# Retention layer, causal attention layer and gated mixture of experts, eight batches

A Trainium2 kernel in raw Bass, and a series of changes to it. Each change is traced through the code, then its result is given.

The kernel pipelines eight batches through `for it in range(FIRST, LAST)`: in iteration `it`, `lead` serves batch `it + 2`, the retention masks and `before` serve batch `it + 1`, and the experts serve batch `it - 2`. The attention exponents follow `scores_at`: steps 0 to 15 finish groups 2 and 3 of batch `it - 1`, and steps 16 to 31 start groups 0 and 1 of batch `it`; `WEIGH_AT` places seven of the eight matching `weigh` visits of each batch. TensorE fills score banks and three rotating `side` PSUM banks, ScalarE takes exponentials and copies, VectorE takes maxima and normalises, Pool masks and adds, and SP issues the DMAs. The value buffer `v2x` has three slots holding eight values and a one per head, so each `weigh` yields both numerators and softmax sums. Counting semaphores, most of them scaled per batch by `count`, order everything.

## The inputs

The reference program's inputs, by name, type and shape:

~~~text
L0_attn_x: float32 [8, 512, 128]
L0_attn_Wq: float32 [128, 128]
L0_attn_Wk: float32 [128, 128]
L0_attn_Wv: float32 [128, 128]
L0_attn_Wo: float32 [128, 128]
L0_attn_gn_weight: float32 [128]
L0_attn_gn_bias: float32 [128]
L0_ffn_n1_w: float32 [128]
L0_ffn_n2_w: float32 [128]
L0_ffn_wq: float32 [128, 128]
L0_ffn_wk: float32 [128, 128]
L0_ffn_wv: float32 [128, 128]
L0_ffn_wo: float32 [128, 128]
L0_ffn_qn_w: float32 [8]
L0_ffn_kn_w: float32 [8]
L0_ffn_gate_w: float32 [4, 128]
L0_ffn_e0_up: float32 [256, 128]
L0_ffn_e0_down: float32 [128, 256]
L0_ffn_e1_w1: float32 [256, 128]
L0_ffn_e1_w2: float32 [256, 128]
L0_ffn_e1_down: float32 [128, 256]
L0_ffn_e2_l1: float32 [256, 128]
L0_ffn_e2_l2: float32 [256, 256]
L0_ffn_e2_l3: float32 [256, 256]
L0_ffn_e2_l4: float32 [128, 256]
L0_ffn_e3_down: float32 [128, 128]
L0_ffn_e3_up: float32 [256, 128]
L0_ffn_e3_out: float32 [128, 256]
~~~

## The kernel

This version passes the check below. Parts that the changes do not touch are left out, as marked.

~~~python
import numpy as np
from contextlib import ExitStack
import concourse.bass as bass
from concourse import mybir
B, T, C = 8, 512, 128
H, D = 16, 8
NT = T // 128
G, J = 4, 4
SW = 32
SHIFT = 3 * D
PERM = np.array([D * (J * g + j) + d for j in range(J) for d in range(D) for g in range(G)])
M0 = 32
CM = C - M0
E = 4
HID = 256
EPS_LN, EPS_RMS = 1e-5, 1.1920929e-07
NEG = -1e30
FMAX = float(np.finfo(np.float32).max)
RSQRT_SEED = 0x5F3759DF
PROJECTION = ("t_id", "w_qkv1")
ROTATION = ("t_cos", "t_sin", "t_state", "t_g128")
NH = J // 2
CH = C
GK = NT * NH
LAG = 2 * GK
FIRST, LAST = -2, B + 2
WEIGH_AT = {5: (-1, 2, 0), 9: (-1, 2, 1), 13: (-1, 3, 0), 17: (-1, 3, 1), 21: (0, 0, 0), 25: (0, 0, 1), 29: (0, 1, 0)}
MT_AT = {1: (-1, 3), 9: (0, 0), 17: (0, 1), 25: (0, 2)}
NF = 8
SIDE_UNITS = {
# ... lines 31 to 58 left out
FILLED = []
# ... lines 60 to 62 left out
UNIT = {u: i for i, u in enumerate(FILLED)}
def tables():
# ... lines 65 to 71 left out
    dq = gam[None, :] ** loc[:, None] / np.sqrt(D)
    dk = gam[None, :] ** (-loc[:, None].astype(np.float64))
    cos, sin = np.cos(ang), np.sin(ang) * sign
    lay = lambda d, a: (d[:, :, None] * a[:, None, :]).reshape(T, C)[:, PERM]
    cosd = np.concatenate([lay(dq, cos), lay(dk, cos)], 1).reshape(NT, 128, 2 * C).transpose(1, 0, 2)
    sind = np.concatenate([lay(dq, sin), lay(dk, sin)], 1).reshape(NT, 128, 2 * C).transpose(1, 0, 2)
    g128 = np.repeat(gam ** 128, D)
    same = np.arange(C)[:, None] // D == np.arange(C)[None, :] // D
    r = np.arange(128)
    eye = np.eye(128, dtype=f)
    neg = np.where(r[None, :] > r[:, None], NEG, 0.0).astype(f)
    return {
        "t_cos": np.ascontiguousarray(cosd.reshape(128, -1)).astype(f),
        "t_sin": np.ascontiguousarray(sind.reshape(128, -1)).astype(f),
        "t_state": (same * g128[:, None])[PERM].astype(f),
        "t_g128": g128[PERM][:, None].astype(f),
        "t_dsel": ((r[:, None] % SW) // G == np.arange(D)[None, :]).astype(f),
        "t_centre": (np.eye(C) - same / D).astype(f),
        "t_tri": (r[:, None] <= r[None, :]).astype(f),
        "t_idq": np.tile(eye.reshape(4, SW, 128).transpose(1, 0, 2).reshape(SW, -1), (4, 1)),
        "t_ngq": np.tile(neg.reshape(4, SW, 128).transpose(1, 0, 2).reshape(SW, -1), (4, 1)),
        "t_id": np.eye(128, dtype=f),
        "t_first": np.tile((np.arange(E)[None, :] < np.arange(E)[:, None]).astype(f).reshape(1, E * E), (128, 1)),
    }
def build(nc, A):
    f32, f32r, bf16, i32 = mybir.dt.float32, mybir.dt.float32r, mybir.dt.bfloat16, mybir.dt.int32
    ALU, ACT, AX = mybir.AluOpType, mybir.ActivationFunctionType, mybir.AxisListType
    ctx = ExitStack()
    with ctx:
        def sb(name, shape, dt=f32):
            return ctx.enter_context(nc.sbuf_tensor(name, shape, dt))
        def pb(name, shape):
            return ctx.enter_context(nc.psum_tensor(name, shape, f32))
        def sem(name):
            return ctx.enter_context(nc.semaphore(name))
        mb = pb("maxima", [128, 2, 512])
        eb = pb("scores", [128, 2, 512])
        po = pb("outs", [128, 512])
        px = [pb(f"side{i}", [128, 512]) for i in range(3)]
        ww = {}
        for name, ap in A.items():
            if name.startswith(("w_", "t_")) and name not in ("t_idq", "t_ngq"):
                ww[name] = sb("sb_" + name, list(ap.shape))
        w1, wo1, w2, wo2 = (ww[n] for n in ("w_qkv1", "w_o1", "w_qkv2", "w_o2"))
        ident, tri, centre = ww["t_id"], ww["t_tri"], ww["t_centre"]
        cos_t = ww["t_cos"][:].rearrange("p (t c) -> p t c", t=NT)
        sin_t = ww["t_sin"][:].rearrange("p (t c) -> p t c", t=NT)
        w1p = sb("w1p", [128, 2 * C])
        w2p = sb("w2p", [128, 2 * C])
        idq = sb("idq", [128, J, 128], bf16)
        ngq = sb("ngq", [128, J, 128], bf16)
        wsel = sb("wsel", [128, 3, D])
        wqk = sb("wqk", [128, 1])
        x_in = sb("x_in", [128, 2, NT, C])
        xn = sb("xn", [128, NT, C])
        xnT = sb("xnT", [128, T])
        chT = sb("chT", [128, T])
        nat = sb("nat", [128, NT, C])
        o1 = sb("o1", [128, NT, C])
        x1 = sb("x1", [128, 3, NT, C])
        z = sb("z", [128, 3, NT, C])
        v1x = sb("v1x", [128, NT, H * SW + 3 * D])
        v2x = sb("v2x", [128, 3, NT, H * SW + 2 * D])
        qs1 = sb("qs1", [128, G, T], f32r)
        ks1 = sb("ks1", [128, G, T], f32r)
        qs = sb("qs", [128, 2, G, T], f32r)
        ks = sb("ks", [128, 2, G, T], f32r)
        state = sb("state", [128, 3, C])
        qT = sb("qT", [128, T])
        p = sb("p", [128, J * 128 * (4 + 3 + 2 + 1)])
        PE_AT = [0, 2048, 3584, 4608, 5120]
        p2 = [p[:, PE_AT[kt]:PE_AT[kt + 1]].rearrange("p (j n) -> p j n", j=J) for kt in range(NT)]
        p1 = p[:, 0:2 * J * T].rearrange("p (a j n) -> p a j n", a=2, j=J)
        oT = sb("oT", [128, 2, T])
        nat2 = sb("nat2", [128, NT, C])
        aoT = xnT
        xfT = sb("xfT", [128, T])
        yout = sb("yout", [128, NT, C])
        weighted = sb("weighted", [128, NT, E, CM])
        hA = sb("hA", [128, 2, T])
        hB = sb("hB", [128, 2, T])
        h0 = sb("h0", [128, 2, T])
        h1 = sb("h1", [128, 2, T])
        h3 = sb("h3", [128, 2, T])
        h3a = h0[:, 0, :]
        sil = hB
        halved = lambda ap: ap[:].rearrange("p a (b c) -> p (a b) c", b=2)
# ... lines 159 to 177 left out
        def counted(name, gain=1):
            s = sem(name)
            gains[s] = gain
            return s
# ... lines 182 to 250 left out
        def count(s, b, n):
            return b * gains[s] + n
        def on(b):
            return 0 <= b < B
        def bc(ap, n):
            return ap.unsqueeze(len(ap.shape)).broadcast_to(list(ap.shape) + [n])
        SIDE_READ = {"N20": (n2_read, 1), "N21": (n2_read, 2), "AO": (aoT_ready, 1), "WO2": (y_ready, 1), "XF": (xfT_ready, 1),
# ... lines 258 to 270 left out
        def scores_at(it, k):
            g, i = (2 + k // GK) % G, k % GK
            return (it - 1 if k < LAG else it), g, i // NH, i % NH
        def pieces(ap, blocks=NT):
            return ap.rearrange("p (t c) -> p t c", t=blocks)
        block = ctx.enter_context(nc.Block())
        @block.tensor
        def _(pe):
            def side(name, b):
                n = UNIT[name, b]
                if n >= len(px):
                    prev, pb_ = FILLED[n - len(px)]
                    s, c = SIDE_READ[prev]
                    pe.wait_ge(s, count(s, pb_, c))
                return px[n % len(px)]
            def transposed(dst, src):
                for t in range(NT):
                    last = nc.tensor.transpose(dst[:, t * 128:(t + 1) * 128], src(t), ident[:])
                last.then_inc(side_filled, 1)
            def maxima(b, k):
                g, qt, hp = k // GK, k % GK // NH, k % NH
                if k == 0:
                    pe.wait_ge(spread2_q, count(spread2_q, b, 12 * 16))
                    pe.wait_ge(spread2_k, count(spread2_k, b, 12 * 16))
                if count(max_read, b, k) > 0:
                    pe.wait_ge(max_read, count(max_read, b, k))
                n = 128 * qt
                for i in range(2):
                    rows = slice(SW * (2 * hp + i), SW * (2 * hp + i) + SHIFT)
                    nc.tensor.matmul(mb[:, i, 0:n + 128], qs[rows, b % 2, g, n:n + 128], ks[rows, b % 2, g, 0:n + 128],
                                     start=True, stop=False, skip_group_check=True)
                for r in range(J):
                    for i in range(2):
                        rows = slice(SW * (2 * hp + i), SW * (2 * hp + i) + SW)
                        last = nc.tensor.matmul(mb[:, i, n + SW * r:n + 128], idq[rows, r, :], ngq[rows, r, SW * r:128],
                                                start=False, stop=r == J - 1, skip_group_check=True)
                last.then_inc(m_filled, 1)
            def exponents(it, k):
                b, g, kt, hp = scores_at(it, k)
                if not on(b):
                    return
                i8 = GK * g + NH * kt + hp
                if i8 % GK == 0:
                    pe.wait_ge(shift_ready[g], count(shift_ready[g], b, J * 16))
                if count(exp_done, b, i8) > 0:
                    pe.wait_ge(exp_done, count(exp_done, b, i8))
                n = T - 128 * kt
                for i in range(2):
                    rows = slice(SW * (2 * hp + i), SW * (2 * hp + i) + SHIFT + 1)
                    last = nc.tensor.matmul(eb[:, i, 0:n], ks[rows, b % 2, g, 128 * kt:128 * kt + 128],
                                            qs[rows, b % 2, g, 128 * kt:T], start=True, stop=True)
                last.then_inc(e_filled, 1)
            def weigh(b, g, half):
                if not on(b):
# ... lines 325 to 328 left out
                        pe.wait_ge(oT_ready, count(oT_ready, b, x))
                    if x == 1 and on(b + 2):
                        pe.wait_ge(outT_ready, count(outT_ready, b + 2, 1))
                units = GK * g + 2 * NH * (half + 1)
                pe.wait_ge(exp_done, count(exp_done, b, units))
                pe.wait_ge(exp_masked, count(exp_masked, b, units))
                for kt in (2 * half, 2 * half + 1):
                    for j in range(J):
                        at = SW * (J * g + j) + (2 * D, 0)[a]
                        last = nc.tensor.matmul(po[SW * j:SW * j + SW, 128 * kt:T], v2x[:, b % 3, kt, at:at + SW],
                                                p2[kt][:, j, :], start=a == 0 and kt == 0, stop=a == 1 and kt == NT - 1,
                                                skip_group_check=True)
                last.then_inc(weighed, 1)
            def maxima_transposed(b, g):
                dst = side(f"MT{g}", b)
                pe.wait_ge(max_read, count(max_read, b, GK * (g + 1)))
                nc.tensor.transpose(dst[0:J * NT, 0:128], mneg[:, g].rearrange("p j t -> p (j t)"), ident[:])\
                    .then_inc(side_filled, 1)
            def retained_scores(b, t):
                if t == 0:
                    pe.wait_ge(spread1_q, count(spread1_q, b, 12 * 16))
                    pe.wait_ge(spread1_k, count(spread1_k, b, 12 * 16))
                at = slice(128 * t, 128 * t + 128)
                for j in range(J):
                    dst = side(f"SC{t}{j}", b)
                    rows = slice(SW * j, SW * j + SHIFT)
                    for g in range(G):
                        last = nc.tensor.matmul(dst[:, 128 * g:128 * g + 128], ks1[rows, g, at], qs1[rows, g, at],
                                                start=True, stop=True)
                    last.then_inc(side_filled, 1)
            def retain(b, t):
                at = slice(128 * t, 128 * t + 128)
# ... lines 361 to 369 left out
                for j in range(J):
                    for g in range(G):
                        w = SHIFT + SW * (J * g + j) - D * j
                        last = nc.tensor.matmul(po[SW * g:SW * g + SW, at], v1x[:, t, w:w + SW],
                                                p1[:, t % 2, j, 128 * g:128 * g + 128], start=t == 0 and j == 0, stop=j == J - 1,
                                                skip_group_check=True)
                last.then_inc(retained, 1)
            def output(dst, src, w, n):
                for t in range(NT):
                    last = nc.tensor.matmul(dst[:, t * n:(t + 1) * n], src[:, t * 128:(t + 1) * 128], w[:], start=True, stop=True)
                last.then_inc(side_filled, 1)
            def qkv(name, b, t, src, wp, w):
                dst, at = side(name, b), slice(128 * t, 128 * t + 128)
                nc.tensor.matmul(dst[:, 0:2 * C], src[:, at], wp[:], start=True, stop=True)
                nc.tensor.matmul(dst[:, 2 * C:3 * C], src[:, at], w[:, 2 * C:3 * C], start=True, stop=True)\
                    .then_inc(side_filled, 1)
            def up(name, b, w, m, src, blocks=1):
                dst = side(name, b)
                n = w.shape[-1] // blocks
                for k in range(blocks):
                    last = nc.tensor.matmul(dst[:, :], w[:, k * n + m * 128:k * n + (m + 1) * 128], src(k),
                                            start=k == 0, stop=k == blocks - 1)
                last.then_inc(side_filled, 1)
# ... lines 393 to 470 left out
            def tail(b, s):
                if s == 20:
                    for x in range(2):
                        dst = side(f"N2{x}", b)
                        pe.wait_ge(oT_ready, count(oT_ready, b, x + 1))
                        transposed(dst, lambda t: oT[:, x, t * 128:(t + 1) * 128])
                if s == 22:
                    dst = side("AO", b)
                    pe.wait_ge(n2_read, count(n2_read, b, 2))
                    transposed(dst, lambda t: nat2[:, t, :])
                if s == 23:
                    dst = side("WO2", b)
                    pe.wait_ge(aoT_ready, count(aoT_ready, b, 1))
                    output(dst, aoT, wo2, CM)
                if s == 27:
                    dst = side("XF", b)
                    pe.wait_ge(xf_ready, count(xf_ready, b, 1))
                    transposed(dst, lambda t: nat2[:, t, :])
                if s == 28:
                    dst = side("GATE", b)
                    pe.wait_ge(xfT_ready, count(xfT_ready, b, 1))
                    output(dst, xfT, ww["w_gate"], E)
# ... lines 493 to 533 left out
        def _(act):
            A_ = nc.scalar.activation
            def side(name, b):
                act.wait_ge(side_filled, UNIT[name, b] + 1)
                return px[UNIT[name, b] % len(px)]
            def exponents(it, k):
                b, g, kt, hp = scores_at(it, k)
                if not on(b):
                    return
                i8 = GK * g + NH * kt + hp
                act.wait_ge(e_filled, count(e_filled, b, i8 + 1))
                if hp == 0:
                    visits = count(weighed, b, 2 * g - 2 + (1 if kt < 2 else 2))
                    if visits > 0:
                        act.wait_ge(weighed, visits)
                    if g == 2 and on(b + 2):
                        act.wait_ge(retained, count(retained, b + 2, NT))
                n = T - 128 * kt
                A_(p2[kt][:, 2 * hp:2 * hp + 2, :], eb[:, :, 0:n], ACT.Exp, scale=float(D) ** -0.5).then_inc(exp_done, 1)
            def unmasked(b, t, j):
                src = side(f"SC{t}{j}", b)
                if j == 1:
                    if on(b - 2):
                        act.wait_ge(weighed, count(weighed, b - 2, 3 + min(t, 1)))
                    if t >= 2:
                        act.wait_ge(retained, count(retained, b, t - 1))
                A_(p1[:, t % 2, j], src[:, :], ACT.Copy).then_inc(p1_copied, 1)
            def hidden(name, b, dst, func):
                src = side(name, b)
                A_(dst, src[:, :], func).then_inc(h_ready, 1)
            def experts(b, place):
                if place in (0, 1):
                    hidden(f"G{place}", b, sil[:, place, :], ACT.Silu)
                if place == 2:
                    if on(b + 3):
                        act.wait_ge(state_read, count(state_read, b + 3, 1))
                    hidden("L10", b, hA[:, 0, :], ACT.Gelu)
                    hidden("L11", b, hA[:, 1, :], ACT.Gelu)
                    if on(b + 3):
                        act.wait_ge(spread1_q, count(spread1_q, b + 3, 12 * 16))
                        act.wait_ge(spread1_k, count(spread1_k, b + 3, 12 * 16))
                    elif on(b + 2):
                        act.wait_ge(spread2_q, count(spread2_q, b + 2, 12 * 16))
                        act.wait_ge(spread2_k, count(spread2_k, b + 2, 12 * 16))
                    hidden("D3", b, h3a, ACT.Gelu)
                if place == 3:
                    act.wait_ge(h1_ready, count(h1_ready, b, 2))
                    hidden("L20", b, hB[:, 0, :], ACT.Gelu)
                    hidden("L21", b, hB[:, 1, :], ACT.Gelu)
                if place == 4:
                    hidden("U30", b, h3[:, 0, :], ACT.Gelu)
                    hidden("U31", b, h3[:, 1, :], ACT.Gelu)
                if place == 5:
# ... lines 587 to 591 left out
            def down(b, t):
                src = side(f"DN{t}", b)
                if t == 0:
                    act.wait_ge(wts_ready, count(wts_ready, b, 1))
                    if b:
                        act.wait_ge(out_ready, count(out_ready, b, 0))
                for e in range(E):
                    i = A_(weighted[:, t, e, :], src[:, e * CM:(e + 1) * CM], ACT.Copy, scale=wts[:, t, e:e + 1])
                i.then_inc(down_read, 1)
            def before(b, s):
                if s == 0:
                    act.wait_ge(retained, count(retained, b, NT))
                    A_(chT[:, :], po[:, :], ACT.Copy).then_inc(outT_ready, 1)
                if s == 1:
                    src = side("N1", b)
                    A_(o1[:].rearrange("p t c -> p (t c)"), src[:, :], ACT.Copy)
                    A_(hB[:, 0, :], src[:, :], ACT.Square).then_inc(o1_squared, 1)
                if s == 5:
                    src = side("ON", b)
                    A_(chT[:, :], src[:, :], ACT.Identity, scale=ww["w_gn"][:, 0:1], bias=ww["w_gn"][:, 1:2])\
                        .then_inc(onT_ready, 1)
                if s == 10:
                    src = side("H", b)
                    A_(chT[:, :], src[:, :], ACT.Copy, scale=ww["w_n12"][:, 0:1]).then_inc(hT_ready, 1)
                if s in (11, 12):
                    for t in (0, 1) if s == 11 else (2, 3):
                        src = side(f"Q2{t}", b)
                        A_(raw[:, t, :], src[:, 0:2 * C], ACT.Copy)
                        values = v2x[:, b % 3, t, 2 * D:2 * D + H * SW].rearrange("p (h s) -> p h s", s=SW)[:, :, 0:D]
                        A_(values, src[:, 2 * C:3 * C].rearrange("p (h d) -> p h d", d=D), ACT.Copy).then_inc(raw2_ready, 1)
                if s == 18:
                    src = side("TQ2", b)
                    A_(qhl[:, 0, :].bitcast(f32r), src[:, :], ACT.Copy, scale=wqk[:, 0:1]).then_inc(high2_ready, 1)
                    src = side("TK2", b)
                    A_(khl[:, 0, :].bitcast(f32r), src[:, :], ACT.Copy).then_inc(high2_ready, 1)
            def lead(b, s):
                if s == 13:
                    src = side("XN", b)
                    A_(xnT[:, :], src[:, :], ACT.Copy).then_inc(xnT_ready, 1)
                if s in (19, 20):
                    for t in (0, 1) if s == 19 else (2, 3):
                        src = side(f"Q1{t}", b)
                        A_(raw[:, t, :], src[:, 0:2 * C], ACT.Copy)
                        values = v1x[:, t, SHIFT:SHIFT + H * SW].rearrange("p (h s) -> p h s", s=SW)[:, :, 0:D]
                        A_(values, src[:, 2 * C:3 * C].rearrange("p (h d) -> p h d", d=D), ACT.Copy).then_inc(raw1_ready, 1)
                if s == 25:
                    src = side("TQ1", b)
                    if on(b - 1):
                        act.wait_ge(spread2_q, count(spread2_q, b - 1, 12 * 16))
                        act.wait_ge(spread2_k, count(spread2_k, b - 1, 12 * 16))
                    A_(qT[:, :], src[:, :], ACT.Copy).then_inc(qT_ready, 1)
                    A_(qhl[:, 0, :].bitcast(f32r), src[:, :], ACT.Copy).then_inc(high1_ready, 1)
                    src = side("TK1", b)
                    A_(khl[:, 0, :].bitcast(f32r), src[:, :], ACT.Copy).then_inc(high1_ready, 1)
            def tail(b, s):
                if s == 22:
                    src = side("AO", b)
                    A_(aoT[:, :], src[:, :], ACT.Copy).then_inc(aoT_ready, 1)
                if s == 24:
                    act.wait_ge(y_ready, count(y_ready, b, 1))
                    if b:
                        act.wait_ge(out_ready, count(out_ready, b, 0))
                    for t in range(NT):
                        i = A_(weighted[:, t, 0:2, 0:C // 2], z[:, b % 3, t, :].rearrange("p (e c) -> p e c", e=2), ACT.Square, accum_out=gsum[:, t:t + 1])
                    i.then_inc(ysq_ready, 1)
                if s == 27:
                    src = side("XF", b)
                    A_(xfT[:, :], src[:, :], ACT.Copy, scale=ww["w_n12"][:, 1:2]).then_inc(xfT_ready, 1)
                if s == 30:
                    act.wait_ge(logits_ready, count(logits_ready, b, 1))
                    A_(gl[:, 3], gl[:, 2], ACT.Exp).then_inc(gexp_ready, 1)
            def maxima_transposed(b, g):
                src = side(f"MT{g}", b)
                if b:
                    act.wait_ge(shift_ready[g], count(shift_ready[g], b, 0))
                A_(mT[0:J * NT, g, :], src[0:J * NT, 0:128], ACT.Copy).then_inc(mT_ready, 1)
            act.wait_ge(rotation_loaded, 16 * len(ROTATION))
            act.wait_ge(pool_cleared, 1)
            for it in range(FIRST, LAST):
                if it == FIRST + 1:
                    act.wait_ge(consts_made, 1)
                    act.wait_ge(loaded, 16 * (len(ww) + 7 - len(PROJECTION + ROTATION)))
                for place in range(NF):
                    if place in (0, 3, 5) and on(it + 1):
# ... lines 676 to 697 left out
        def _(dve):
            V = nc.vector
            done = [0]
            def step(ins):
                ins.then_inc(dve_step, 1)
                done[0] += 1
                dve.wait_ge(dve_step, done[0])
            def side(name, b):
                dve.wait_ge(side_filled, UNIT[name, b] + 1)
                return px[UNIT[name, b] % len(px)]
            def rsqrt(name):
                v, i, y, t = (a[:] for a in scratch[name])
                step(V.tensor_scalar(i, v.bitcast(i32), 1, None, ALU.logical_shift_right))
                step(V.tensor_scalar(y.bitcast(i32), i, -1, RSQRT_SEED, ALU.mult, ALU.add))
                for _ in range(3):
                    step(V.tensor_tensor(t, y, y, ALU.mult))
                    step(V.scalar_tensor_tensor(t, t, -0.5, v, ALU.mult, ALU.mult))
                    step(V.scalar_tensor_tensor(y, t, 1.5, y, ALU.add, ALU.mult))
            def moments(src, n):
                for t in range(NT):
                    i = V.bn_stats(stats[:, n, t, :], src[:, t, :])
                step(i)
                for t in range(NT):
                    i = V.bn_aggr(mv[:, n, t, :], stats[:, n, t, :])
                step(i)
            def maxima(b, k):
                g, qt, hp = k // GK, k % GK // NH, k % NH
                dve.wait_ge(m_filled, count(m_filled, b, k + 1))
                if k % GK == 0 and b:
                    dve.wait_ge(mT_ready, count(mT_ready, b - 1, g + 1))
                V.tensor_reduce(mneg[:, g, 2 * hp:2 * hp + 2, qt], mb[:, :, 0:128 * (qt + 1)], AX.X, ALU.max, negate=True)\
                    .then_inc(max_read, 1)
            def masked(b, t, j):
                src = side(f"SC{t}{j}", b)
                if j == 0:
                    if on(b - 2):
                        dve.wait_ge(weighed, count(weighed, b - 2, 3 + min(t, 1)))
                    if t >= 2:
                        dve.wait_ge(retained, count(retained, b, t - 1))
                V.tensor_tensor(p1[:, t % 2, j].rearrange("p (g n) -> p g n", g=G), src[:].rearrange("p (g n) -> p g n", g=G),
                                tri[:].unsqueeze(1).broadcast_to([128, G, 128]), ALU.mult).then_inc(p1_ready, 1)
            def take_output(b, x):
                dve.wait_ge(weighed, count(weighed, b, 4 * (x + 1)))
                V.tensor_copy(oT[:, x, :], po[:]).then_inc(oT_ready, 1)
            def experts(b, place):
                if place in (0, 1):
                    src = side(f"U{place}", b)
                    dve.wait_ge(h_ready, count(h_ready, b, 1 + place))
                    V.tensor_tensor(h1[:, place, :], src[:], sil[:, place, :], ALU.mult).then_inc(h1_ready, 1)
                if place == 2:
                    router(b)
            def logits(b):
                src = side("GATE", b)[:, 0:NT * E].rearrange("p (t e) -> p t e", e=E)
                V.tensor_scalar(gl[:, 0], src, 0.0, FMAX, ALU.max, ALU.min)
                V.tensor_scalar(gl[:, 1], src, 0.0, -FMAX, ALU.min, ALU.max).then_inc(logits_read, 1)
                dve.wait_ge(logits_read, count(logits_read, b, 1))
                step(V.tensor_tensor(gl[:, 4], gl[:, 0], gl[:, 1], ALU.add))
                step(V.tensor_reduce(bsum[:, 0, :], gl[:, 4], AX.X, ALU.max))
                V.tensor_tensor(gl[:, 2], gl[:, 4], bc(bsum[:, 0, :], E), ALU.subtract).then_inc(logits_ready, 1)
# ... lines 757 to 779 left out
            def before(b, s):
# ... lines 781 to 826 left out
                if s == 18:
                    src = side("TQ2", b)
                    dve.wait_ge(high2_ready, count(high2_ready, b, 1))
                    V.scalar_tensor_tensor(qhl[:, 1, :].bitcast(f32r), src[:, :], wqk[:, 0:1], qhl[:, 0, :], ALU.mult, ALU.subtract)\
                        .then_inc(low2_ready, 1)
                    src = side("TK2", b)
                    dve.wait_ge(high2_ready, count(high2_ready, b, 2))
                    V.tensor_tensor(khl[:, 1, :].bitcast(f32r), src[:, :], khl[:, 0, :], ALU.subtract).then_inc(low2_ready, 1)
            def lead(b, s):
                rv, _, ry, _ = scratch["lead"]
                if s == 10:
                    dve.wait_ge(x_loaded, count(x_loaded, b, 16))
                    moments(x_in[:, b % 2], 0)
                if s == 11:
# ... lines 841 to 847 left out
                if s in (20, 21):
                    m = s - 20
                    dve.wait_ge(raw1_ready, count(raw1_ready, b, 2 * m + 2))
                    tt = slice(2 * m, 2 * m + 2)
                    halves = lambda ap, k: ap.rearrange("p t (a e) -> p t a e", e=SW)[:, :, :, 16 * k:16 * k + 16]
# ... lines 853 to 855 left out
                if s == 26:
                    src = side("TK1", b)
                    dve.wait_ge(high1_ready, count(high1_ready, b, 2))
                    V.tensor_tensor(khl[:, 1, :].bitcast(f32r), src[:, :], khl[:, 0, :], ALU.subtract).then_inc(low1_k, 1)
                    src = side("ST", b)
                    V.tensor_tensor(state[:], pieces(src[:, 0:3 * C], 3), ww["t_state"][:].unsqueeze(1).broadcast_to([128, 3, C]),
                                    ALU.mult).then_inc(state_read, 1)
                    dve.wait_ge(state_read, count(state_read, b, 1))
                    for t in (1, 2):
                        V.scalar_tensor_tensor(state[:, t, :], state[:, t - 1, :], ww["t_g128"][:, 0:1], state[:, t, :],
                                               ALU.mult, ALU.add).then_inc(state_ready, 1)
                        dve.wait_ge(state_ready, count(state_ready, b, t))
            def tail(b, s):
                if s == 18:
                    take_output(b, 1)
                if s == 20:
                    for x in range(2):
                        src = side(f"N2{x}", b)[:].rearrange("p (a e) -> p a e", e=2 * D)
                        step(V.reciprocal(rcp[:, x, :], src[:, :, D]))
                        V.tensor_tensor(nat2[:, :, 64 * x:64 * x + 64].rearrange("p t (s d) -> p t s d", d=D),
                                        src[:, :, 0:D].rearrange("p (t s) d -> p t s d", t=NT),
                                        bc(rcp[:, x, :].rearrange("p (t s) -> p t s", t=NT), D), ALU.mult).then_inc(n2_read, 1)
                if s == 24:
                    src = side("WO2", b)
                    V.tensor_tensor(z[:, b % 3, :, M0:C], z[:, b % 3, :, M0:C], pieces(src[:, 0:NT * CM]), ALU.add)\
                        .then_inc(y_ready, 1)
                rv, _, ry, _ = scratch["tail"]
                if s == 25:
                    dve.wait_ge(ysq_ready, count(ysq_ready, b, 1))
                    step(V.tensor_scalar(rv[:], gsum[:], 1.0 / C, EPS_RMS, ALU.mult, ALU.add))
                    rsqrt("tail")
                    for t in range(NT):
                        i = V.tensor_scalar(nat2[:, t, :], z[:, b % 3, t, :], ry[:, t:t + 1], None, ALU.mult)
                    i.then_inc(xf_ready, 1)
                if s == 29:
                    logits(b)
            laid = lambda ap: ap.rearrange("p (g j d) -> p j d g", g=G, d=D)
            dst = lambda ap: ap.rearrange("p (j d g) -> p j d g", g=G, d=D)
            dve.wait_ge(projection_loaded, 16 * len(PROJECTION))
            for n in range(2):
                V.tensor_copy(dst(w1p[:, n * C:(n + 1) * C]), laid(w1[:, n * C:(n + 1) * C])).then_inc(weights_laid, 1)
            dve.wait_ge(rotation_loaded, 16 * len(ROTATION))
            for it in range(FIRST, LAST):
                if it == FIRST + 1:
                    dve.wait_ge(loaded, 16 * (len(ww) + 7 - len(PROJECTION + ROTATION)))
                    dve.wait_ge(masks_loaded, 2 * 16)
                    for n in range(2):
                        V.tensor_copy(dst(w2p[:, n * C:(n + 1) * C]), laid(w2[:, n * C:(n + 1) * C]))
                    V.tensor_copy(idq[:].rearrange("p r q -> p (r q)"), p[:, 0:512])
                    V.tensor_copy(ngq[:].rearrange("p r q -> p (r q)"), p[:, 512:1024])
                    step(V.tensor_tensor(wsel[:, 0, :], ww["w_qk"][:, 0:D], ww["w_qk"][:, D:2 * D], ALU.mult))
                    step(V.tensor_tensor(wsel[:, 1, :], wsel[:, 0, :], ww["t_dsel"][:], ALU.mult))
                    V.tensor_reduce(wqk[:], wsel[:, 1, :], AX.X, ALU.add).then_inc(consts_made, 1)
                    dve.wait_ge(consts_made, 1)
                for place in range(NF):
                    if place in (0, 3, 5) and on(it + 1):
                        for j in (0, 2):
                            masked(it + 1, {0: 0, 3: 2, 5: 3}[place], j)
                    if on(it - 2):
# ... lines 915 to 930 left out
        def _(pool):
            Q = nc.gpsimd
            def exponents(it, k):
                b, g, kt, hp = scores_at(it, k)
                if not on(b):
                    return
                i8 = GK * g + NH * kt + hp
                pool.wait_ge(exp_done, count(exp_done, b, i8 + 1))
                diag = p2[kt][:, 2 * hp:2 * hp + 2, 0:128]
                Q.affine_select(out=diag, in_=diag, compare_op=ALU.is_ge, fill=0.0, base=0, pattern=[[0, 2], [1, 128]],
                                channel_multiplier=-1).then_inc(exp_masked, 1)
            def masked(b, t):
                for n in range(2):
                    pool.wait_ge(p1_copied, count(p1_copied, b, 2 * t + n + 1))
                    part = p1[:, t % 2, 2 * n + 1].rearrange("p (g n) -> p g n", g=G)
                    Q.affine_select(out=part, in_=part, compare_op=ALU.is_ge, fill=0.0, base=0, pattern=[[0, G], [1, 128]],
                                    channel_multiplier=-1).then_inc(p1_masked, 1)
            def down(b, t):
                pool.wait_ge(down_read, count(down_read, b, t + 1))
                Q.tensor_tensor(weighted[:, t, 0:2, :], weighted[:, t, 0:2, :], weighted[:, t, 2:4, :], ALU.add)\
                    .then_inc(sum_step, 1)
                pool.wait_ge(sum_step, count(sum_step, b, 2 * t + 1))
                Q.tensor_tensor(weighted[:, t, 0, :], weighted[:, t, 0, :], weighted[:, t, 1, :], ALU.add)\
                    .then_inc(sum_step, 1)
                pool.wait_ge(sum_step, count(sum_step, b, 2 * t + 2))
                Q.tensor_tensor(yout[:, t, M0:C], yout[:, t, M0:C], weighted[:, t, 0, :], ALU.add).then_inc(out_ready, 1)
            def before(b, s):
                if s in (12, 13):
                    m = s - 12
                    pool.wait_ge(raw2_ready, count(raw2_ready, b, 2 * m + 2))
                    tt = slice(2 * m, 2 * m + 2)
                    Q.tensor_tensor(sq[:, tt, :], raw[:, tt, :], raw[:, tt, :], ALU.mult).then_inc(sq2_ready, 1)
# ... lines 963 to 974 left out
            def tail(b, s):
                if s == 25:
                    pool.wait_ge(y_ready, count(y_ready, b, 1))
                    if b:
                        pool.wait_ge(out_stored, count(out_stored, b, 0))
                    Q.tensor_tensor(yout[:], x1[:, b % 3], z[:, b % 3], ALU.add).then_inc(base_ready, 1)
                    pool.wait_ge(base_ready, count(base_ready, b, 1))
            Q.memset(v1x[:], 0.0).then_inc(pool_cleared, 1)
            Q.memset(ks[:].bitcast(f32), 1.0)
            Q.memset(v2x[:], 0.0).then_inc(consts_cleared, 1)
            pool.wait_ge(consts_cleared, 1)
            for par in range(3):
                for t in range(NT):
                    ones = v2x[:, par, t, 2 * D:2 * D + H * SW].rearrange("p (h s) -> p h s", s=SW)[:, :, D:D + 1]
                    i = Q.memset(ones, 1.0)
            i.then_inc(consts_cleared, 1)
            for it in range(FIRST, LAST):
                for place in range(NF):
                    if place in (0, 1, 3, 5) and on(it + 1):
                        masked(it + 1, {0: 0, 1: 1, 3: 2, 5: 3}[place])
                for s in range(G * GK):
# ... lines 996 to 1005 left out
        def _(sp):
            x_v = A["x"].rearrange("b (t p) c -> b p t c", p=128)
            out_v = A["out"].rearrange("b (t p) c -> b p t c", p=128)
            def load(b):
                if b >= 2:
                    sp.wait_ge(x1_ready, count(x1_ready, b - 2, 1))
                sp.dma_start(x_in[:, b % 2], x_v[b]).then_inc(x_loaded, 16)
            def spread(dst, parts, order, signal):
                for j in range(J):
                    for r, part in enumerate(order):
                        sp.dma_start(dst[SW * j + D * r:SW * j + D * r + D, :, :].bitcast(f32),
                                     parts[SW * j:SW * j + SW, part, :]).then_inc(signal, 16)
            def shift(b, g):
                sp.wait_ge(mT_ready, count(mT_ready, b, g + 1))
                for j in range(J):
                    sp.dma_start(qs[SW * j + SHIFT:SW * j + SHIFT + 1, b % 2, g, :].bitcast(f32),
                                 mT[NT * j:NT * j + NT, g, :].bitcast(f32)).then_inc(shift_ready[g], 16)
            def before(b, s):
                if s == 19:
                    if b >= 2:
                        sp.wait_ge(e_filled, count(e_filled, b - 2, G * GK))
                    sp.wait_ge(low2_ready, count(low2_ready, b, 1))
                    spread(qs[:, b % 2], qhl, (0, 0, 1), spread2_q)
                    sp.wait_ge(low2_ready, count(low2_ready, b, 2))
                    spread(ks[:, b % 2], khl, (0, 1, 0), spread2_k)
            def lead(b, s):
                if s == 26:
                    if b:
                        sp.wait_ge(side_filled, UNIT["SC33", b - 1] + 1)
                    sp.wait_ge(low1_q, count(low1_q, b, 1))
                    spread(qs1, qhl, (0, 0, 1), spread1_q)
                    sp.wait_ge(high1_ready, count(high1_ready, b, 2))
                    sp.wait_ge(low1_k, count(low1_k, b, 1))
                    spread(ks1, khl, (0, 1, 0), spread1_k)
            def store(b):
                sp.wait_ge(out_ready, count(out_ready, b, NT))
                sp.dma_start(out_v[b], yout[:]).then_inc(out_stored, 16)
            load(0)
            for name in PROJECTION:
                sp.dma_start(ww[name][:], A[name]).then_inc(projection_loaded, 16)
            for name in ROTATION:
                sp.dma_start(ww[name][:], A[name]).then_inc(rotation_loaded, 16)
            sp.dma_start(p[:, 0:512], A["t_idq"]).then_inc(masks_loaded, 16)
            sp.dma_start(p[:, 512:1024], A["t_ngq"]).then_inc(masks_loaded, 16)
            for name, dst in ww.items():
                if name == "w_o2":
                    for x in range(2):
                        for j in range(J):
                            rows = A[name][64 * x:64 * x + 64, :].rearrange("(a j d) c -> j a d c", a=2, j=J)
                            sp.dma_start(dst[64 * x + 16 * j:64 * x + 16 * j + 16, :], rows[j]).then_inc(loaded, 16)
                elif name not in PROJECTION + ROTATION:
                    sp.dma_start(dst[:], A[name]).then_inc(loaded, 16)
            for it in range(FIRST, LAST):
                if it == FIRST + 1:
                    sp.wait_ge(consts_cleared, 2)
                if on(it + 2) and it > FIRST:
                    load(it + 2)
                for s in range(G * GK):
# ... lines 1064 to 1069 left out
                    if on(it + 2):
                        lead(it + 2, s)
            sp.wait_ge(out_stored, count(out_stored, B, 0))
def kernel(**inputs):
    import numpy as _np
# ... lines 1075 to 1077 left out
    I = {k: _np.asarray(v) for k, v in inputs.items()}
# ... lines 1079 to 1081 left out
    def blocks(m, n=None):
        m = m if n is None else m[:, n:]
        return m.reshape(-1, 128, m.shape[1]).transpose(1, 0, 2).reshape(128, -1)
# ... lines 1085 to 1104 left out
    for name, v in arrays.items():
        v = _np.ascontiguousarray(v)
        send[name + "_dram"] = v
        A[name] = nc.dram_tensor(name + "_dram", v.shape, _mybir.dt.from_np(v.dtype), kind="ExternalInput").ap()
    A["out"] = nc.dram_tensor("out_dram", (B, T, C), _mybir.dt.float32, kind="ExternalOutput").ap()
# ... lines 1110 to 1113 left out
~~~

## The check

Each version is built for the chip and then run in the instruction-level simulator with its race detector on. The run must end, and the outputs must be finite and agree with the reference within bounds. A version can fail by a data race (a PSUM bank conflict among them), a semaphore race, a deadlock, NaN or inf, wrong values, a read of memory that it has not written, or a refusal by the build. The simulator fills memory that was never written with NaN and refuses most reads of bytes that still belong to an earlier tile.

## Change 1, to the kernel above

~~~diff
--- before.py
+++ after.py
@@ -131,7 +131,7 @@
         x1 = sb("x1", [128, 3, NT, C])
         z = sb("z", [128, 3, NT, C])
         v1x = sb("v1x", [128, NT, H * SW + 3 * D])
-        v2x = sb("v2x", [128, 3, NT, H * SW + 2 * D])
+        v2x = sb("v2x", [128, 2, NT, H * SW + 2 * D])
         qs1 = sb("qs1", [128, G, T], f32r)
         ks1 = sb("ks1", [128, G, T], f32r)
         qs = sb("qs", [128, 2, G, T], f32r)
@@ -144,8 +144,9 @@
         p1 = p[:, 0:2 * J * T].rearrange("p (a j n) -> p a j n", a=2, j=J)
         oT = sb("oT", [128, 2, T])
         nat2 = sb("nat2", [128, NT, C])
-        aoT = xnT
+        aoT = sb("aoT", [128, T])
         xfT = sb("xfT", [128, T])
+        ysq = sb("ysq", [128, NT, C])
         yout = sb("yout", [128, NT, C])
         weighted = sb("weighted", [128, NT, E, CM])
         hA = sb("hA", [128, 2, T])
@@ -335,7 +336,7 @@
                 for kt in (2 * half, 2 * half + 1):
                     for j in range(J):
                         at = SW * (J * g + j) + (2 * D, 0)[a]
-                        last = nc.tensor.matmul(po[SW * j:SW * j + SW, 128 * kt:T], v2x[:, b % 3, kt, at:at + SW],
+                        last = nc.tensor.matmul(po[SW * j:SW * j + SW, 128 * kt:T], v2x[:, b % 2, kt, at:at + SW],
                                                 p2[kt][:, j, :], start=a == 0 and kt == 0, stop=a == 1 and kt == NT - 1,
                                                 skip_group_check=True)
                 last.then_inc(weighed, 1)
@@ -617,7 +618,7 @@
                     for t in (0, 1) if s == 11 else (2, 3):
                         src = side(f"Q2{t}", b)
                         A_(raw[:, t, :], src[:, 0:2 * C], ACT.Copy)
-                        values = v2x[:, b % 3, t, 2 * D:2 * D + H * SW].rearrange("p (h s) -> p h s", s=SW)[:, :, 0:D]
+                        values = v2x[:, b % 2, t, 2 * D:2 * D + H * SW].rearrange("p (h s) -> p h s", s=SW)[:, :, 0:D]
                         A_(values, src[:, 2 * C:3 * C].rearrange("p (h d) -> p h d", d=D), ACT.Copy).then_inc(raw2_ready, 1)
                 if s == 18:
                     src = side("TQ2", b)
@@ -983,7 +984,7 @@
             Q.memset(ks[:].bitcast(f32), 1.0)
             Q.memset(v2x[:], 0.0).then_inc(consts_cleared, 1)
             pool.wait_ge(consts_cleared, 1)
-            for par in range(3):
+            for par in range(2):
                 for t in range(NT):
                     ones = v2x[:, par, t, 2 * D:2 * D + H * SW].rearrange("p (h s) -> p h s", s=SW)[:, :, D:D + 1]
                     i = Q.memset(ones, 1.0)
~~~

`v2x` shrinks from three slots to two with all shown indexing by `b % 2`, `aoT` gets its own buffer instead of sharing `xnT`, and an unused `ysq` is allocated. Two things are to be checked: whether `aoT` is still written before and read after `aoT_ready`, and whether the copy of batch `b`'s values waits for the last `weigh` of batch `b - 2`.

ScalarE writes `aoT` at step 22 with `.then_inc(aoT_ready, 1)`, and TensorE at step 23 waits for that count before `output(dst, aoT, wo2, CM)`. The next batch's write waits in `side("AO", b)` for transposes that TensorE issues after those matmuls. The Trainium skill (TensorE: Matmul & The Clock Gate) has matmuls complete in program order, so the separate buffer is ordered both ways. `ysq` is only allocated.

Batch `b`'s values are copied at steps 11 and 12 of iteration `b - 1`, after a wait on `side_filled` alone. In that iteration `scores_at` gives group 3 of batch `b - 2` to `k` 8 to 15. `WEIGH_AT` puts `weigh(b - 2, 3, 0)` at step 13 and `weigh(b - 2, 3, 1)` at step 17, both reading slot `b % 2`.

The second needs `GK * 3 + 2 * NH * 2 = 32` units of `exp_done`. The units of `k` 13 to 15 follow step 12 in ScalarE's FIFO queue, so the copies are finished before this read may begin. Over `kt` 2 and 3 at least, heads 12 to 15 of batches 0 to 5 are weighed with values two batches later: ordered, finite and wrong.

Verdict: it gives wrong values.

Result: the version gave wrong values.

~~~text
output 0 (8, 512, 128): relative error 6.611e-01 (under 2e-2 is asked for); farthest at (1, 109, 99): 0.6803711652755737 for -64.57339477539062
~~~

## Change 2, to the kernel above

~~~diff
--- before.py
+++ after.py
@@ -78,7 +78,6 @@
     g128 = np.repeat(gam ** 128, D)
     same = np.arange(C)[:, None] // D == np.arange(C)[None, :] // D
     r = np.arange(128)
-    eye = np.eye(128, dtype=f)
     neg = np.where(r[None, :] > r[:, None], NEG, 0.0).astype(f)
     return {
         "t_cos": np.ascontiguousarray(cosd.reshape(128, -1)).astype(f),
@@ -88,8 +87,7 @@
         "t_dsel": ((r[:, None] % SW) // G == np.arange(D)[None, :]).astype(f),
         "t_centre": (np.eye(C) - same / D).astype(f),
         "t_tri": (r[:, None] <= r[None, :]).astype(f),
-        "t_idq": np.tile(eye.reshape(4, SW, 128).transpose(1, 0, 2).reshape(SW, -1), (4, 1)),
-        "t_ngq": np.tile(neg.reshape(4, SW, 128).transpose(1, 0, 2).reshape(SW, -1), (4, 1)),
+        "t_neg": neg,
         "t_id": np.eye(128, dtype=f),
         "t_first": np.tile((np.arange(E)[None, :] < np.arange(E)[:, None]).astype(f).reshape(1, E * E), (128, 1)),
     }
@@ -110,7 +108,7 @@
         px = [pb(f"side{i}", [128, 512]) for i in range(3)]
         ww = {}
         for name, ap in A.items():
-            if name.startswith(("w_", "t_")) and name not in ("t_idq", "t_ngq"):
+            if name.startswith(("w_", "t_")) and name != "t_neg":
                 ww[name] = sb("sb_" + name, list(ap.shape))
         w1, wo1, w2, wo2 = (ww[n] for n in ("w_qkv1", "w_o1", "w_qkv2", "w_o2"))
         ident, tri, centre = ww["t_id"], ww["t_tri"], ww["t_centre"]
@@ -118,8 +116,8 @@
         sin_t = ww["t_sin"][:].rearrange("p (t c) -> p t c", t=NT)
         w1p = sb("w1p", [128, 2 * C])
         w2p = sb("w2p", [128, 2 * C])
-        idq = sb("idq", [128, J, 128], bf16)
-        ngq = sb("ngq", [128, J, 128], bf16)
+        idb = sb("idb", [128, 128], bf16)
+        negb = sb("negb", [128, 128], bf16)
         wsel = sb("wsel", [128, 3, D])
         wqk = sb("wqk", [128, 1])
         x_in = sb("x_in", [128, 2, NT, C])
@@ -299,11 +297,8 @@
                     rows = slice(SW * (2 * hp + i), SW * (2 * hp + i) + SHIFT)
                     nc.tensor.matmul(mb[:, i, 0:n + 128], qs[rows, b % 2, g, n:n + 128], ks[rows, b % 2, g, 0:n + 128],
                                      start=True, stop=False, skip_group_check=True)
-                for r in range(J):
-                    for i in range(2):
-                        rows = slice(SW * (2 * hp + i), SW * (2 * hp + i) + SW)
-                        last = nc.tensor.matmul(mb[:, i, n + SW * r:n + 128], idq[rows, r, :], ngq[rows, r, SW * r:128],
-                                                start=False, stop=r == J - 1, skip_group_check=True)
+                for i in range(2):
+                    last = nc.tensor.matmul(mb[:, i, n:n + 128], idb[:], negb[:], start=False, stop=True, skip_group_check=True)
                 last.then_inc(m_filled, 1)
             def exponents(it, k):
                 b, g, kt, hp = scores_at(it, k)
@@ -617,7 +612,7 @@
                     for t in (0, 1) if s == 11 else (2, 3):
                         src = side(f"Q2{t}", b)
                         A_(raw[:, t, :], src[:, 0:2 * C], ACT.Copy)
-                        values = v2x[:, b % 3, t, 2 * D:2 * D + H * SW].rearrange("p (h s) -> p h s", s=SW)[:, :, 0:D]
+                        values = v2x[:, b % 2, t, 2 * D:2 * D + H * SW].rearrange("p (h s) -> p h s", s=SW)[:, :, 0:D]
                         A_(values, src[:, 2 * C:3 * C].rearrange("p (h d) -> p h d", d=D), ACT.Copy).then_inc(raw2_ready, 1)
                 if s == 18:
                     src = side("TQ2", b)
@@ -898,11 +893,11 @@
             for it in range(FIRST, LAST):
                 if it == FIRST + 1:
                     dve.wait_ge(loaded, 16 * (len(ww) + 7 - len(PROJECTION + ROTATION)))
-                    dve.wait_ge(masks_loaded, 2 * 16)
+                    dve.wait_ge(masks_loaded, 16)
                     for n in range(2):
                         V.tensor_copy(dst(w2p[:, n * C:(n + 1) * C]), laid(w2[:, n * C:(n + 1) * C]))
-                    V.tensor_copy(idq[:].rearrange("p r q -> p (r q)"), p[:, 0:512])
-                    V.tensor_copy(ngq[:].rearrange("p r q -> p (r q)"), p[:, 512:1024])
+                    V.tensor_copy(idb[:], ident[:])
+                    V.tensor_copy(negb[:], p[:, 0:128])
                     step(V.tensor_tensor(wsel[:, 0, :], ww["w_qk"][:, 0:D], ww["w_qk"][:, D:2 * D], ALU.mult))
                     step(V.tensor_tensor(wsel[:, 1, :], wsel[:, 0, :], ww["t_dsel"][:], ALU.mult))
                     V.tensor_reduce(wqk[:], wsel[:, 1, :], AX.X, ALU.add).then_inc(consts_made, 1)
@@ -1045,8 +1040,7 @@
                 sp.dma_start(ww[name][:], A[name]).then_inc(projection_loaded, 16)
             for name in ROTATION:
                 sp.dma_start(ww[name][:], A[name]).then_inc(rotation_loaded, 16)
-            sp.dma_start(p[:, 0:512], A["t_idq"]).then_inc(masks_loaded, 16)
-            sp.dma_start(p[:, 512:1024], A["t_ngq"]).then_inc(masks_loaded, 16)
+            sp.dma_start(p[:, 0:128], A["t_neg"]).then_inc(masks_loaded, 16)
             for name, dst in ww.items():
                 if name == "w_o2":
                     for x in range(2):
~~~

The four-part causal mask from `idq` and `ngq` becomes one matmul of `idb` and `negb` per score tile, and the ScalarE copy of values selects its `v2x` slot by `b % 2`. Two things are to be checked: whether the new matmul adds `NEG` to exactly the masked entries of `mb`, and whether `weigh` reads the slot holding its own batch's values.

`neg` holds `NEG` where `r[None, :] > r[:, None]`, that is, key after query, and 0 elsewhere. The Trainium skill (TensorE: Matmul & The Clock Gate) defines a matmul as `lhsT.T @ rhs`; with `idb` copied from `ident` the product is `negb`. It lands on `mb[:, i, n:n + 128]` with `start=False`, after the `start=True` matmul wrote columns `0:n + 128` of that bank, so it adds there. Exactly the later keys of the diagonal block get `NEG`. One mask DMA gives 16 and the wait asks 16; `t_neg` is kept out of `ww`, so the `loaded` count is unchanged. The mask holds.

The values go to slots 0, 1, 0, 1, 0, 1, 0, 1 for batches 0 to 7, and `weigh` still reads `b % 3`: 0, 1, 2, 0, 1, 2, 0, 1. Batches 2 and 5 read slot 2, which holds zeros and ones but no values. Batch 3 reads slot 0 while its values are in slot 1, and batch 4 reads slot 1 while its values are in slot 0.

The softmax sums stay correct, since ones are set in three slots. The numerators of batches 2 to 5 are zero or foreign, so the outputs are finite and wrong.

Verdict: it gives wrong values.

Result: the version gave wrong values.

~~~text
output 0 (8, 512, 128): relative error 9.077e-01 (under 2e-2 is asked for); farthest at (4, 446, 75): -51.397064208984375 for 41.148597717285156
~~~

## Change 3, to the kernel above

~~~diff
--- before.py
+++ after.py
@@ -131,7 +131,7 @@
         x1 = sb("x1", [128, 3, NT, C])
         z = sb("z", [128, 3, NT, C])
         v1x = sb("v1x", [128, NT, H * SW + 3 * D])
-        v2x = sb("v2x", [128, 3, NT, H * SW + 2 * D])
+        v2x = sb("v2x", [128, 2, NT, H * SW + 2 * D])
         qs1 = sb("qs1", [128, G, T], f32r)
         ks1 = sb("ks1", [128, G, T], f32r)
         qs = sb("qs", [128, 2, G, T], f32r)
@@ -144,8 +144,9 @@
         p1 = p[:, 0:2 * J * T].rearrange("p (a j n) -> p a j n", a=2, j=J)
         oT = sb("oT", [128, 2, T])
         nat2 = sb("nat2", [128, NT, C])
-        aoT = xnT
+        aoT = sb("aoT", [128, T])
         xfT = sb("xfT", [128, T])
+        ysq = sb("ysq", [128, NT, C])
         yout = sb("yout", [128, NT, C])
         weighted = sb("weighted", [128, NT, E, CM])
         hA = sb("hA", [128, 2, T])
@@ -335,7 +336,7 @@
                 for kt in (2 * half, 2 * half + 1):
                     for j in range(J):
                         at = SW * (J * g + j) + (2 * D, 0)[a]
-                        last = nc.tensor.matmul(po[SW * j:SW * j + SW, 128 * kt:T], v2x[:, b % 3, kt, at:at + SW],
+                        last = nc.tensor.matmul(po[SW * j:SW * j + SW, 128 * kt:T], v2x[:, b % 2, kt, at:at + SW],
                                                 p2[kt][:, j, :], start=a == 0 and kt == 0, stop=a == 1 and kt == NT - 1,
                                                 skip_group_check=True)
                 last.then_inc(weighed, 1)
@@ -572,9 +573,6 @@
                     if on(b + 3):
                         act.wait_ge(spread1_q, count(spread1_q, b + 3, 12 * 16))
                         act.wait_ge(spread1_k, count(spread1_k, b + 3, 12 * 16))
-                    elif on(b + 2):
-                        act.wait_ge(spread2_q, count(spread2_q, b + 2, 12 * 16))
-                        act.wait_ge(spread2_k, count(spread2_k, b + 2, 12 * 16))
                     hidden("D3", b, h3a, ACT.Gelu)
                 if place == 3:
                     act.wait_ge(h1_ready, count(h1_ready, b, 2))
@@ -617,7 +615,7 @@
                     for t in (0, 1) if s == 11 else (2, 3):
                         src = side(f"Q2{t}", b)
                         A_(raw[:, t, :], src[:, 0:2 * C], ACT.Copy)
-                        values = v2x[:, b % 3, t, 2 * D:2 * D + H * SW].rearrange("p (h s) -> p h s", s=SW)[:, :, 0:D]
+                        values = v2x[:, b % 2, t, 2 * D:2 * D + H * SW].rearrange("p (h s) -> p h s", s=SW)[:, :, 0:D]
                         A_(values, src[:, 2 * C:3 * C].rearrange("p (h d) -> p h d", d=D), ACT.Copy).then_inc(raw2_ready, 1)
                 if s == 18:
                     src = side("TQ2", b)
@@ -649,10 +647,8 @@
                     A_(aoT[:, :], src[:, :], ACT.Copy).then_inc(aoT_ready, 1)
                 if s == 24:
                     act.wait_ge(y_ready, count(y_ready, b, 1))
-                    if b:
-                        act.wait_ge(out_ready, count(out_ready, b, 0))
                     for t in range(NT):
-                        i = A_(weighted[:, t, 0:2, 0:C // 2], z[:, b % 3, t, :].rearrange("p (e c) -> p e c", e=2), ACT.Square, accum_out=gsum[:, t:t + 1])
+                        i = A_(ysq[:, t, :], z[:, b % 3, t, :], ACT.Square, accum_out=gsum[:, t:t + 1])
                     i.then_inc(ysq_ready, 1)
                 if s == 27:
                     src = side("XF", b)
@@ -983,7 +979,7 @@
             Q.memset(ks[:].bitcast(f32), 1.0)
             Q.memset(v2x[:], 0.0).then_inc(consts_cleared, 1)
             pool.wait_ge(consts_cleared, 1)
-            for par in range(3):
+            for par in range(2):
                 for t in range(NT):
                     ones = v2x[:, par, t, 2 * D:2 * D + H * SW].rearrange("p (h s) -> p h s", s=SW)[:, :, D:D + 1]
                     i = Q.memset(ones, 1.0)
~~~

`v2x` drops to two slots, `aoT` and `ysq` become separate buffers, and ScalarE loses the `out_ready` wait before the squares and the `elif` waits before `D3`. Two things are to be checked: whether `D3`'s write of `h3a` is safe without `spread2_q` and `spread2_k`, and whether values enter slot `b % 2` only after `weigh` has finished with batch `b - 2`.

`h3a` is `h0[:, 0, :]`, written by `hidden("D3", b, h3a, ACT.Gelu)`. The branch that remains holds this write for `spread1_q` and `spread1_k`, the DMAs that read `qhl` and `khl`; `lead` holds its write of `qhl` for the `spread2` pair. So `h3a` is memory those DMAs read. The removed `elif` served one batch: `on(b + 3)` false and `on(b + 2)` true give `b = 5`, guarding batch 7's spread.

Each spread of `qhl` is 12 DMAs of 16, or 192. ScalarE's last wait on `spread2_q` is in `lead(7, 25)`, for batch 6, at 7 × 192. SP issues batch 7's spread at step 19 of iteration 6, and `D3` of batch 5 comes in iteration 7, waiting only on `side_filled`. The order `(0, 0, 1)` reads part 0 twice per `j`, so the write to `h0` is unordered against those reads: a data race.

Batch `b`'s copy into slot `b % 2` has no wait on `weighed` and precedes `weigh(b - 2, 3, 1)`, a second fault. `exp_done` orders that pair, so it only spoils values, compared after the run; the race is met during it.

Verdict: it fails with a data race.

Result: the version failed with a data race.

~~~text
RaceCondition: Single-core race (core 0)
WRITE(h0) without proper synchronization with prior op READ(h0) that updates spread2_q to 1376, but this WRITE only waited on spread2_q >= 1344. The prior op is SDMA packets on HWDGE queue of SP (qSPDynamicHW) engines 0,1,2,3,4,5,6,7 (#516 on engine 0).
Prior Instruction I-13408 :  SP DMACopy out=[dt.float32@qs_set+34816:[[4096, 8], [512, 4], [1, 512]]] in=[dt.float32@h0_set:[[1024, 32], [1, 1], [1, 512]]] queue=qSPDynamicHW mode=Copy oob_is_err=True cce_op=AluOpType.bypass single_packet=False ant_dge_precooked=False  update:S[spread2_q]+=16
Current Instruction I-8770 : ACT Activation wait:S[side_filled]>=437 out=[dt.float32@h0_set:[[1024, 128], [1, 512]]] in=[dt.float32@side1_set:[[512, 128], [1, 512]], 0, 1, 0] func=ActivationFunctionType.Gelu  update:S[h_ready]++1
~~~
